# A change to a kernel

A Trainium2 kernel in Tile for eight cores. Each change is traced through the code before it is run; then its result is given, and at the end why.

## The inputs

From the reference program:

~~~python
kernel_name = 'mk_adaln_d1_jaxref_r8_4c51af'
~~~

The reference program's inputs, by name, type and shape, before any split over the cores:

~~~text
L0_attn_x: bfloat16 [1, 2048, 256]
L0_attn_in_proj_w: bfloat16 [1160, 256]
L0_attn_conv_w: bfloat16 [640, 4]
L0_attn_conv_b: bfloat16 [640]
L0_attn_dt_bias: bfloat16 [8]
L0_attn_A_log: bfloat16 [8]
L0_attn_D: bfloat16 [8]
L0_attn_norm_w: bfloat16 [512]
L0_attn_out_proj_w: bfloat16 [256, 512]
L0_ffn_router_w: bfloat16 [256, 64]
L0_ffn_router_bias: bfloat16 [64]
L0_ffn_wg: bfloat16 [64, 256, 64]
L0_ffn_wu: bfloat16 [64, 256, 64]
L0_ffn_wd: bfloat16 [64, 64, 256]
L0_ffn_swg: bfloat16 [2, 256, 256]
L0_ffn_swu: bfloat16 [2, 256, 256]
L0_ffn_swd: bfloat16 [2, 256, 256]
L0_c: bfloat16 [1, 256]
L0_wmod: bfloat16 [256, 1536]
~~~

## The kernel

This version passes the check below.

~~~python
import contextlib
import numpy as np
import ml_dtypes
import concourse.bass as bass
from concourse import mybir
from concourse.libnrt import PhysicalAddress
from concourse.replica_groups import get_dma_mask_from_physical, logical_to_physical_core_id
BF = mybir.dt.bfloat16
F32 = mybir.dt.float32
ACT = mybir.ActivationFunctionType
ALU = mybir.AluOpType
NC8 = 8
ALL = [list(range(NC8))]
def input_shard_spec():
    return {}
def _tables():
    i = np.arange(128)
    ident = np.eye(128, dtype=np.float32)
    U = (i[:, None] > i[None, :]).astype(np.float32)
    V = (i[:, None] <= i[None, :]).astype(np.float32)
    one = np.ones((128, 128), np.float32)
    dup = ident[:, 64:128]
    nhi = i % 16
    dm = (np.arange(16)[None, :] == nhi[:, None]).astype(np.float32)
    cb = np.concatenate([ident, dup, U, V, one, V, dm], axis=1).astype(ml_dtypes.bfloat16)
    core = np.zeros((NC8, 128, 130), np.float32)
    jj = i // 16
    for r in range(NC8):
        core[r, :, 0] = float(r > 0)
        core[r, :, 1] = (jj < r)
        for k in range(NC8):
            core[r, k, 2:130] = ((jj < k) & (k < r))
    return cb, core
def kernel(tc, ins, outs):
    nc = tc.nc
    cb_np, core_np = _tables()
    cb_d = nc.inline_tensor(cb_np, name="k_cb")
    core_d = nc.inline_tensor(core_np, name="k_core")
    out = outs[0]
    x_d = ins["L0_attn_x"]
    pools = []
    def mkpool(**kw):
        p = tc.tile_pool(**kw)
        pools.append(p)
        return p.__enter__()
    cst = mkpool(name="cst", bufs=1)
    wk = mkpool(name="wk", bufs=1)
    act_pool = mkpool(name="actp", bufs=12)
    sg_pool = mkpool(name="sgp", bufs=3)
    ps = mkpool(name="ps", bufs=6, space=bass.MemoryType.PSUM)
    pa = mkpool(name="pa", bufs=1, space=bass.MemoryType.PSUM)
    dr = mkpool(name="dr", bufs=1, space=bass.MemoryType.DRAM)
    def psum(shape, dt=F32):
        return ps.tile(shape, dt, tag="b", name="psb")
    V = nc.vector
    S = nc.scalar
    G = nc.gpsimd
    T = nc.tensor
    def mm(o, l, r, start, stop):
        return T.matmul(o, l, r, start=start, stop=stop)
    SY = nc.sync
    BID = mybir.EngineType
    stack = contextlib.ExitStack()
    stack.enter_context(tc.manual_schedule(engines={BID.PE, BID.DVE, BID.Activation, BID.SP, BID.Pool}))
    S.preload_act_table_set("natural_log_exp_and_others")
    cT = cst.tile([128, 2], BF, name="cT")
    S.dma_start(cT[:], ins["L0_c"][0, :].rearrange("(k p) -> p k", p=128))
    cw = cst.tile([128, 5, 4], BF, name="cw")
    S.dma_start(cw[:], ins["L0_attn_conv_w"][:, :].rearrange("(t p) k -> p t k", p=128))
    cbA = cst.tile([128, 192], BF, name="cbA")
    S.dma_start(cbA[:], cb_d[:, 0:192])
    ident = cbA[:, 0:128]
    identx = cbA[:, 0:192]
    wmod = cst.tile([128, 2, 1536], BF, name="wmod")
    wm_v = ins["L0_wmod"][:, :].rearrange("(k p) m -> p k m", p=128)
    win = cst.tile([128, 9, 256], BF, name="win")
    ipw = ins["L0_attn_in_proj_w"]
    pid = SY.partition_id()
    xt = wk.tile([128, 2, 256], BF, name="xt")
    SY.dma_start(xt[:], x_d[0, bass.ds(pid * 256, 256), :].rearrange("(t p) d -> p t d", p=128))
    xh = wk.tile([4, 256], BF, name="xh")
    SY.dma_start(xh[:], x_d[0, bass.ds((pid * 256 + 2044) % 2048, 4), :])
    SY.dma_start(win[:, 4:9, :], ipw[512:1152, :].rearrange("(t p) d -> p t d", p=128))
    wdtr = cst.tile([8, 256], BF, name="wdtr")
    SY.dma_start(wdtr[:], ipw[1152:1160, :])
    cbB = cst.tile([128, 528], BF, name="cbB")
    SY.dma_start(cbB[:], cb_d[:, 192:720])
    Ub = cbB[:, 0:128]
    Vb = cbB[:, 128:256]
    V1b = cbB[:, 128:384]
    maskG = cbB[:, 128:512]
    dm = cbB[:, 512:528]
    onesb = cbB[:, 256:384]
    SY.dma_start(win[:, 0:4, :], ipw[0:512, :].rearrange("(t p) d -> p t d", p=128))
    core = cst.tile([128, 130], F32, name="core")
    SY.dma_start(core[:], core_d[bass.ds(pid, 1), :, :].rearrange("a p c -> p (a c)"))
    flag = core[:, 0:1]
    valid = core[:, 1:2]
    sel = core[0:8, 2:130]
    SY.dma_start(wmod[:, :, 512:1536], wm_v[:, :, 512:1536])
    wor = cst.tile([128, 2, 512], BF, name="wor")
    SY.dma_start(wor[:], ins["L0_attn_out_proj_w"][:, :].rearrange("(t p) e -> p t e", p=128))
    rw = cst.tile([128, 2, 64], BF, name="rw")
    SY.dma_start(rw[:], ins["L0_ffn_router_w"][:, :].rearrange("(p k) e -> p k e", k=2))
    swg = cst.tile([128, 2, 2, 256], BF, name="swg")
    SY.dma_start(swg[:], ins["L0_ffn_swg"][:, :, :].rearrange("s (p k) h -> p s k h", k=2))
    swu = cst.tile([128, 2, 2, 256], BF, name="swu")
    SY.dma_start(swu[:], ins["L0_ffn_swu"][:, :, :].rearrange("s (p k) h -> p s k h", k=2))
    hv = cst.tile([128, 3, 8], BF, name="hv")
    G.dma_start(hv[:, 1, :], ins["L0_attn_A_log"][:].partition_broadcast(128))
    cbr = cst.tile([1, 640], BF, name="cbr")
    G.dma_start(cbr[:], ins["L0_attn_conv_b"][:].unsqueeze(0))
    G.dma_start(hv[:, 0, :], ins["L0_attn_dt_bias"][:].partition_broadcast(128))
    G.dma_start(wmod[:, :, 0:512], wm_v[:, :, 0:512])
    NCH = 8
    EC = 64 // NCH
    wgs, wus, wds = [], [], []
    for c in range(NCH):
        wgs.append(cst.tile([128, EC, 2, 64], BF, name=f"wg{c}"))
        wus.append(cst.tile([128, EC, 2, 64], BF, name=f"wu{c}"))
        wds.append(cst.tile([128, EC // 2, 256], BF, name=f"wd{c}"))
    def load_gu0(c):
        es = slice(c * EC, (c + 1) * EC)
        return [SY.dma_start(wgs[c][:], ins["L0_ffn_wg"][es, :, :].rearrange("e (p k) f -> p e k f", k=2))]
    def load_gu1(c):
        es = slice(c * EC, (c + 1) * EC)
        return [SY.dma_start(wus[c][:], ins["L0_ffn_wu"][es, :, :].rearrange("e (p k) f -> p e k f", k=2))]
    def load_gu(c):
        return load_gu0(c) + load_gu1(c)
    def load_d(c):
        es = slice(c * EC, (c + 1) * EC)
        return [SY.dma_start(wds[c][:], ins["L0_ffn_wd"][es, :, :].rearrange("(i a) f d -> (a f) i d", a=2))]
    acc = [pa.tile([128, 512], F32, name=f"acc{t}") for t in range(2)]
    warm = cst.tile([128, 512], BF, name="warm")
    V.memset(warm[:], 0.0)
    epsb = cst.tile([128, 2], F32, name="epsb")
    V.memset(epsb[:, 0:1], 1e-5)
    V.memset(epsb[:, 1:2], 1e-6)
    lw = wk.tile([128, 8, 112], BF, name="lw")
    V.memset(lw[:], 0.0)
    def dummy(n, cols=512):
        for _ in range(n):
            mm(acc[1][:, 0:cols], warm[:, 0:128], warm[:, 0:cols], True, True)
    def gated(d, name):
        tc.add_manual_dep(d.ins, name, mybir.DependencyInfo(mybir.DependencyClass.Sync, mybir.DependencyReason.DATA), reason="order")
    recvA = wk.tile([8, 8], F32, name="recvA")
    colA = tc.collective(replica_groups=ALL, shared_outs=[recvA[:]], sems=1)
    ccA = colA.__enter__()
    dummy(9)
    csl = cst.tile([128, 4, 2], F32, name="csl")
    S.activation(csl[:, 0, :], cT[:], ACT.Exp, scale=-1.0)
    V.tensor_scalar_add(csl[:, 1, :], csl[:, 0, :], 1.0)
    V.reciprocal(csl[:, 2, :], csl[:, 1, :])
    cs = cst.tile([128, 2], BF, name="cs")
    V.tensor_mul(cs[:], csl[:, 2, :], cT[:])
    csb = cst.tile([128, 2, 128], BF, name="csb")
    md = cst.tile([128, 12], F32, name="md")
    mdp = cst.tile([128, 4], F32, name="mdp")
    def modmm(m, mps):
        sec = m // 2
        for k in range(2):
            if sec in (3, 4):
                l = wmod[:, k, sec * 256 + (m % 2):(sec + 1) * 256:2]
            else:
                l = wmod[:, k, m * 128:(m + 1) * 128]
            mm(mps[:, m:m + 1], l, cs[:, k:k + 1], k == 0, k == 1)
    dg = cst.tile([128, 4, 4, 128], BF, name="dg")
    dgx = cst.tile([128, 4, 192], BF, name="dgx")
    cwf = cst.tile([128, 5, 4], F32, name="cwf")
    def mkdg(eng, ft, k):
        o, i = (dg[:, ft, k, :], ident) if ft < 4 else (dgx[:, k, :], identx)
        if eng is S:
            S.mul(o, i, cwf[:, ft, k:k + 1])
        else:
            eng.tensor_scalar_mul(o, i, cwf[:, ft, k:k + 1])
    V.tensor_copy(cwf[:], cw[:])
    for k in range(4):
        mkdg(V, 0, k)
    for k in range(4):
        mkdg(S, 1, k)
    for ft in (2, 3):
        for k in range(4):
            mkdg(G, ft, k)
    G.dma_start(hv[:, 2, :], ins["L0_attn_D"][:].partition_broadcast(128))
    nwT = cst.tile([128, 4], BF, name="nwT")
    G.dma_start(nwT[:], ins["L0_attn_norm_w"][:].rearrange("(t p) -> p t", p=128))
    rb = cst.tile([128, 64], BF, name="rb")
    G.dma_start(rb[:], ins["L0_ffn_router_bias"][:].partition_broadcast(128))
    G.tensor_copy(csb[:], cs[:].unsqueeze(2).to_broadcast([128, 2, 128]))
    An = cst.tile([128, 8], F32, name="An")
    S.activation(An[:], hv[:, 1, :], ACT.Exp)
    z = wk.tile([128, 2, 256], BF, name="z")
    zh = wk.tile([4, 256], BF, name="zh")
    st1 = wk.tile([128, 3, 6], F32, name="st1")
    ag1 = wk.tile([128, 3, 4], F32, name="ag1")
    winT = cst.tile([128, 2, 1160], BF, name="winT")
    wtp = [psum([128, 640], BF) for _ in range(2)]
    dummy(1)
    for kd in (1, 0):
        p = wtp[kd]
        for j, t in enumerate(range(4, 9)):
            T.transpose(p[:, j * 128:(j + 1) * 128], win[:, t, kd * 128:(kd + 1) * 128], ident)
    dummy(1)
    wdp = psum([128, 2, 8], BF)
    for kd in range(2):
        T.transpose(wdp[:, kd, :], wdtr[:, kd * 128:(kd + 1) * 128], ident[0:8, 0:8])
    V.bn_stats(st1[:, 0, :], xt[:, 0, :])
    V.bn_stats(st1[:, 1, :], xt[:, 1, :])
    V.bn_aggr(ag1[:, 0, 0:2], st1[:, 0, :])
    V.bn_aggr(ag1[:, 1, 0:2], st1[:, 1, :])
    V.bn_stats(st1[0:4, 2, :], xh[:])
    V.bn_aggr(ag1[0:4, 2, 0:2], st1[0:4, 2, :])
    S.activation(ag1[:, 0:2, 2], ag1[:, 0:2, 1], ACT.Ln, bias=epsb[:, 0:1])
    S.activation(ag1[:, 0:2, 3], ag1[:, 0:2, 2], ACT.Exp, scale=-0.5)
    S.activation(ag1[0:4, 2, 2:3], ag1[0:4, 2, 1:2], ACT.Ln, bias=epsb[0:4, 0:1])
    S.activation(ag1[0:4, 2, 3:4], ag1[0:4, 2, 2:3], ACT.Exp, scale=-0.5)
    V.tensor_copy(winT[:, 1, 512:1152], wtp[1][:])
    for t in range(2):
        V.tensor_scalar(z[:, t, :], xt[:, t, :], ag1[:, t, 0:1], ag1[:, t, 3:4], ALU.subtract, ALU.mult)
    V.tensor_scalar(zh[:], xh[:], ag1[0:4, 2, 0:1], ag1[0:4, 2, 3:4], ALU.subtract, ALU.mult)
    S.copy(winT[:, 0, 512:1152], wtp[0][:])
    onesr = cbB[0:1, 256:384]
    hT = wk.tile([128, 2, 260], BF, name="hT")
    mps = psum([128, 12])
    for m in range(4):
        modmm(m, mps)
    dummy(1)
    hp_ = [psum([128, 260], BF) for _ in range(2)]
    for t in range(2):
        for kd in range(2):
            T.transpose(hp_[kd][:, 4 + t * 128:4 + (t + 1) * 128], z[:, t, kd * 128:(kd + 1) * 128], ident)
    for kd in range(2):
        T.transpose(hp_[kd][:, 0:4], zh[:, kd * 128:(kd + 1) * 128], ident[0:4, 0:4])
    for t in range(2):
        if t:
            dummy(1)
        mm(acc[t][:], onesr, cbr[:, 0:512], True, False)
    V.tensor_scalar_add(mdp[:, 0:2], mps[:, 2:4], 1.0)
    V.tensor_copy(md[:, 0:4], mps[:, 0:4])
    V.tensor_copy(winT[:, :, 1152:1160], wdp[:])
    V.tensor_scalar(hT[:, 0, 0:260], hp_[0][:, 0:260], mdp[:, 0:1], md[:, 0:1], ALU.mult, ALU.add)
    S.activation(hT[:, 1, 0:260], hp_[1][:, 0:260], ACT.Identity, bias=md[:, 1:2], scale=mdp[:, 1:2])
    dps = psum([128, 2, 8])
    for t in range(2):
        for kd in range(2):
            mm(dps[:, t, :], hT[:, kd, 4 + t * 128:4 + (t + 1) * 128], winT[:, kd, 1152:1160], kd == 0, False)
        mm(dps[:, t, :], onesr, hv[0:1, 0, :], False, True)
    ub = wk.tile([128, 5, 260], BF, name="ub")
    up = {}
    def umm(ft):
        p = psum([128, 260])
        for kd in range(2):
            mm(p[:, 0:259], winT[:, kd, 512 + ft * 128:512 + (ft + 1) * 128], hT[:, kd, 1:260], kd == 0, kd == 1)
        up[ft] = p
    def uev(ft, eng):
        (S.copy if eng is S else V.tensor_copy)(ub[:, ft, 0:259], up[ft][:, 0:259])
    for ft in range(5):
        umm(ft)
    gate_p = []
    def gateT(kd):
        p = psum([128, 512], BF)
        for t in range(4):
            T.transpose(p[:, t * 128:(t + 1) * 128], win[:, t, kd * 128:(kd + 1) * 128], ident)
        gate_p.append(p)
    gateT(0)
    dtw = wk.tile([128, 6, 2, 8], F32, name="dtw")
    aH = wk.tile([128, 2, 8], BF, name="aH")
    S.activation(dtw[:, 1], dps[:], ACT.Abs)
    S.activation(dtw[:, 2], dtw[:, 1], ACT.Exp, scale=-1.0)
    S.activation(dtw[:, 3], dtw[:, 2], ACT.Ln, bias=1.0)
    for k in range(4):
        mkdg(V, 4, k)
    V.scalar_tensor_tensor(dtw[:, 4], dps[:], 0.0, dtw[:, 3], ALU.max, ALU.add)
    V.scalar_tensor_tensor(aH[:, 1::-1, :], dtw[:, 4], -1.0, An[:].unsqueeze(1).to_broadcast([128, 2, 8]), ALU.mult, ALU.mult)
    dt = dtw[:, 4]
    abf = aH[:, 1::-1, :]
    uev(0, S)
    uev(1, S)
    uev(2, S)
    uev(3, V)
    uev(4, V)
    def convx(t, fts):
        for ft in fts:
            for k in range(4):
                mm(acc[t][:, ft * 128:(ft + 1) * 128], ub[:, ft, t * 128 + k:t * 128 + k + 128], dg[:, ft, k, :], False, k == 3 and ft == 3)
    xs = wk.tile([128, 2, 512], BF, name="xs")
    xd = wk.tile([128, 2, 512], BF, name="xd")
    Bs = wk.tile([128, 2, 64], BF, name="Bs")
    eps_ = psum([128, 26])
    aHf = aH[:].rearrange("p a h -> p (a h)")
    mm(eps_[:, 0:16], Ub, aHf[:, 0:16], True, False)
    mm(eps_[:, 8:16], onesb, aHf[:, 0:8], False, False)
    mm(eps_[:, 16:24], onesb, aHf[:, 0:8], False, False)
    mm(eps_[:, 16:24], onesb, aHf[:, 8:16], False, False)
    for hh in range(2):
        mm(eps_[hh * 64:(hh + 1) * 64, 24:25], cbr[0:1, 576:640], onesr[:, 0:1], False, True)
    wE = wk.tile([128, 2, 2, 8], F32, name="wE")
    atot = wk.tile([1, 8], F32, name="atot")
    S.activation(wE[:, 0], eps_[:, 0:16].rearrange("p (a h) -> p a h", a=2), ACT.Exp)
    S.copy(atot[:], eps_[0:1, 16:24])
    gateT(1)
    S.preload_act_table_set("silu_and_others")
    (sA,) = ccA.sems
    iA = ccA.remote_dma_broadcast_einops(recvA[:], atot[:], remote_sem=sA, repeat="R p c -> S (R p) c")
    ccA.wait_inc(sA, iA, acquire=[recvA[:]])
    colA.__exit__(None, None, None)
    V.tensor_scalar_mul(ub[:, :, 0:3], ub[:, :, 0:3], flag)
    wgi = V.tensor_mul(wE[:, 1, ::-1, :], wE[:, 0], dt[:, ::-1, :])
    wgt = wE[:, 1]
    aU = wk.tile([128, 2, 8, 128], BF, name="aU")
    def mkaU(E, t):
        E.tensor_mul(aU[:, t], Ub.unsqueeze(1).to_broadcast([128, 8, 128]), abf[:, t, :].unsqueeze(2).to_broadcast([128, 8, 128]))
    mkaU(G, 0)
    V.tensor_copy(winT[:, 0, 0:512], gate_p[0][:])
    V.tensor_copy(winT[:, 1, 0:512], gate_p[1][:])
    convx(1, (0, 1, 2, 3))
    pB = psum([128, 2, 64])
    for t in range(2):
        for k in range(4):
            mm(pB[:, t, :], ub[:, 4, t * 128 + k:t * 128 + k + 128], dgx[:, k, 0:64], k == 0, False)
        mm(pB[:, t, :], onesr, cbr[:, 512:576], False, True)
    convx(0, (0, 1, 2, 3))
    def silux(t, hf):
        c = slice(hf * 256, hf * 256 + 256)
        S.activation(xs[:, t, c], acc[t][:, c], ACT.Silu)
    def mkxd(t, hf):
        c = slice(hf * 256, hf * 256 + 256)
        V.tensor_mul(xd[:, t, c].rearrange("p (h q) -> p h q", h=4), xs[:, t, c].rearrange("p (h q) -> p h q", h=4),
                     wgt[:, t, hf * 4:hf * 4 + 4].unsqueeze(2).to_broadcast([128, 4, 64]))
    cbC = cst.tile([128, 1], F32, name="cbC")
    V.tensor_copy(cbC[:], eps_[:, 24:25])
    dmv = cst.tile([128, 16], BF, name="dmv")
    V.tensor_scalar_mul(dmv[:], dm, valid)
    mkaU(V, 1)
    silux(1, 0)
    silux(1, 1)
    mkxd(1, 0)
    mkxd(1, 1)
    pC = psum([128, 256])
    for k in range(4):
        mm(pC[:], dgx[:, k, 64:192], ub[:, 4, k:k + 256], k == 0, k == 3)
    sg = wk.tile([128, 4, 256], BF, name="sg")
    sg_p = []
    for i2 in range(2):
        p = psum([128, 2, 256])
        for i in range(2):
            ft = i2 * 2 + i
            for kd in range(2):
                mm(p[:, i, :], winT[:, kd, ft * 128:(ft + 1) * 128], hT[:, kd, 4:260], kd == 0, kd == 1)
        sg_p.append(p)
    S.activation(Bs[:], pB[:], ACT.Silu)
    silux(0, 0)
    silux(0, 1)
    mkxd(0, 0)
    mkxd(0, 1)
    CT = wk.tile([128, 256], BF, name="CT")
    BT = wk.tile([64, 256], BF, name="BT")
    S.activation(CT[:], pC[:], ACT.Silu, bias=cbC[:, 0:1])
    for i2 in range(2):
        S.activation(sg[:, i2 * 2:i2 * 2 + 2, :], sg_p[i2][:], ACT.Silu)
    S.preload_act_table_set("natural_log_exp_and_others")
    mps2 = psum([128, 12])
    for m in range(4, 10):
        modmm(m, mps2)
    xdt = wk.tile([128, 2, 512], BF, name="xdt")
    xD = wk.tile([128, 2, 512], BF, name="xD")
    def mkx(o, t, w):
        G.tensor_mul(o[:, t, :].rearrange("p (h q) -> p h q", h=8), xs[:, t, :].rearrange("p (h q) -> p h q", h=8),
                     w.unsqueeze(2).to_broadcast([128, 8, 64]))
    mkx(xdt, 1, dt[:, 1, :])
    mkx(xD, 1, hv[:, 2, :])
    recvS = wk.tile([128, 4, 512], BF, name="recvS")
    colS = tc.collective(replica_groups=ALL, shared_outs=[recvS[:]], sems=1)
    ccS = colS.__enter__()
    mkx(xdt, 0, dt[:, 0, :])
    sp = psum([64, 512])
    for t in (1, 0):
        for hf in range(2):
            c = slice(hf * 256, hf * 256 + 256)
            mm(sp[:, c], Bs[:, t, :], xd[:, t, c], t == 1 and hf == 0, t == 0 and hf == 1)
    pBT = psum([64, 256], BF)
    for t in range(2):
        T.transpose(pBT[:, t * 128:(t + 1) * 128], Bs[:, t, :], ident)
    st_sb = wk.tile([64, 512], BF, name="st_sb")
    ev = V.tensor_copy(st_sb[:], sp[:])
    (sS,) = ccS.sems
    iS = ccS.remote_dma_broadcast_einops(recvS[:], st_sb[:], remote_sem=sS, repeat="R (b a) c -> S (R a) b c", sizes={"a": 16})
    ccS.wait_inc(sS, iS, acquire=[recvS[:]])
    colS.__exit__(None, None, None)
    swd = cst.tile([128, 4, 256], BF, name="swd")
    stream = []
    def push(ds, after=None):
        for d in ds:
            if len(stream) >= 3:
                gated(d, stream[-3].ins.name)
            if after is not None:
                gated(d, after.ins.name)
                after = None
            stream.append(d)
    push(load_gu(0), wgi)
    push(load_gu(1), ev)
    push([SY.dma_start(swd[:], ins["L0_ffn_swd"][:, :, :].rearrange("s (q p) d -> p (s q) d", p=128))])
    for c in range(2, NCH):
        push(load_gu(c))
        push(load_d(c - 2))
    for c in range(NCH - 2, NCH):
        push(load_d(c))
    V.tensor_copy(BT[:], pBT[:])
    mkx(xD, 0, hv[:, 2, :])
    wps = psum([128, 8])
    mm(wps[:], sel, recvA[:], True, True)
    wx = wk.tile([128, 8], F32, name="wx")
    S.activation(wx[:], wps[:], ACT.Exp)
    L0 = wk.tile([128, 8, 256], BF, name="L0")
    L1 = wk.tile([128, 8, 128], BF, name="L1")
    M0 = wk.tile([128, 8, 256], BF, name="M0")
    M1 = wk.tile([128, 8, 128], BF, name="M1")
    sdo = wk.tile([128, 4, 256], BF, name="sdo")
    Cp = wk.tile([128, 4, 256], BF, name="Cp")
    for i2 in range(2):
        p = psum([128, 2, 256])
        for j in range(2):
            i = i2 * 2 + j
            for hh in range(2):
                q = slice(hh * 64, (hh + 1) * 64)
                h = 2 * i + hh
                mm(p[q, j, :], abf[:, 0, h:h + 1].to_broadcast([128, 64]), V1b, True, False)
                mm(p[q, j, 128:256], abf[:, 1, h:h + 1].to_broadcast([128, 64]), Vb, False, True)
        S.activation(sdo[:, i2 * 2:i2 * 2 + 2, :], p[:], ACT.Exp)
    nwf = cst.tile([128, 4], F32, name="nwf")
    G.tensor_copy(nwf[:], nwT[:])
    gp = psum([128, 384])
    mm(gp[:, 0:256], BT[:, 0:128], CT[0:64, :], True, True)
    mm(gp[:, 256:384], BT[:, 128:256], CT[0:64, 128:256], True, True)
    Gm = wk.tile([128, 384], BF, name="Gm")
    V.tensor_mul(Gm[:], gp[:], maskG)
    V.tensor_copy(md[:, 4:10], mps2[:, 4:10])
    V.tensor_scalar_add(mdp[:, 2:4], md[:, 8:10], 1.0)
    ga = cst.tile([128, 3, 2], F32, name="ga")
    def clampg(o, t0, t1, src):
        V.tensor_scalar(t0, src, 0.0, 0.5, ALU.is_ge, ALU.subtract)
        V.scalar_tensor_tensor(t1, src, -1.0, src, ALU.mult, ALU.max)
        V.tensor_scalar(t1, t1, 0.25, 2.0, ALU.max, ALU.mult)
        V.tensor_mul(o, t0, t1)
    clampg(ga[:, 2, :], ga[:, 0, :], ga[:, 1, :], md[:, 4:6])
    dga = cst.tile([128, 2, 128], BF, name="dga")
    for kh in range(2):
        V.tensor_scalar_mul(dga[:, kh, :], ident, ga[:, 2, kh:kh + 1])
    V.tensor_mul(lw[:, :, 48:64], dmv[:].unsqueeze(1).to_broadcast([128, 8, 16]), wx[:].unsqueeze(2).to_broadcast([128, 8, 16]))
    for t in range(2):
        ts_ = slice(t * 128, (t + 1) * 128)
        G.tensor_mul(Cp[:, :, ts_], sdo[:, :, ts_], CT[:, ts_].unsqueeze(1).to_broadcast([128, 4, 128]))
    for hp in range(4):
        p = psum([128, 2, 256])
        for j in range(2):
            h = hp * 2 + j
            mm(p[:, j, :], aU[:, 0, h, :], V1b, True, False)
            mm(p[:, j, 128:256], abf[:, 1, h:h + 1].to_broadcast([128, 128]), Vb, False, True)
        S.activation(L0[:, hp * 2:hp * 2 + 2, :], p[:], ACT.Exp)
        if hp % 2:
            c = slice(hp * 2 - 2, hp * 2 + 2)
            V.tensor_mul(M0[:, c], L0[:, c], Gm[:, 0:256].unsqueeze(1).to_broadcast([128, 4, 256]))
    yps = [psum([128, 4, 128]) for _ in range(2)]
    sin_p = psum([128, 4, 64])
    sin = wk.tile([128, 4, 64], BF, name="sin")
    yf = wk.tile([128, 2, 4, 128], BF, name="yf")
    ysq = wk.tile([128, 2, 4, 128], BF, name="ysq")
    l1p = []
    for hq in range(2):
        p = psum([128, 4, 128])
        for j in range(4):
            mm(p[:, j, :], aU[:, 1, hq * 4 + j, :], Vb, True, True)
        S.activation(L1[:, hq * 4:hq * 4 + 4, :], p[:], ACT.Exp)
    woT = cst.tile([128, 4, 256], BF, name="woT")
    for i in range(4):
        for b in range(4):
            for hh in range(2):
                h = 2 * i + hh
                mm(sin_p[hh * 64:hh * 64 + 64, i, :], lw[:, h, 48 - b * 16:112 - b * 16], recvS[:, b, h * 64:(h + 1) * 64], b == 0, b == 3)
    V.tensor_copy(sin[:], sin_p[:])
    for t in range(2):
        for i in range(4):
            mm(yps[t][:, i, :], xD[:, t, i * 128:(i + 1) * 128], ident, i == 0, False)
    def ydiag(t, s_, m_):
        for i in range(4):
            for hh in range(2):
                h = i * 2 + hh
                mm(yps[t][hh * 64:(hh + 1) * 64, i, :], xdt[:, s_, h * 64:(h + 1) * 64], m_(h), False, False)
    def yoff(t):
        for i in range(4):
            for hh in range(2):
                q = slice(hh * 64, (hh + 1) * 64)
                mm(yps[t][q, i, :], sin[q, i, :], Cp[q, i, t * 128:(t + 1) * 128], False, i == 3)
    ydiag(0, 0, lambda h: M0[:, h, 0:128])
    yoff(0)
    wop = []
    for e2 in range(2):
        p = psum([128, 2, 256])
        for j in range(2):
            for kh in range(2):
                mm(p[:, j, kh * 128:(kh + 1) * 128], wor[:, kh, (e2 * 2 + j) * 128:(e2 * 2 + j + 1) * 128], dga[:, kh, :], j == 0 and kh == 0, j == 1 and kh == 1)
        wop.append(p)
    for e2 in range(2):
        for j in range(2):
            S.mul(woT[:, e2 * 2 + j, :], wop[e2][:, j, :], nwf[:, e2 * 2 + j:e2 * 2 + j + 1])
    for hq in range(2):
        c = slice(hq * 4, hq * 4 + 4)
        V.tensor_mul(M1[:, c], L1[:, c], Gm[:, 256:384].unsqueeze(1).to_broadcast([128, 4, 128]))
    V.tensor_mul(yf[:, 0], yps[0][:], sg[:, :, 0:128])
    V.tensor_mul(ysq[:, 0], yf[:, 0], yf[:, 0])
    ydiag(1, 0, lambda h: M0[:, h, 128:256])
    yoff_first = False
    ydiag(1, 1, lambda h: M1[:, h, :])
    yoff(1)
    V.tensor_mul(yf[:, 1], yps[1][:], sg[:, :, 128:256])
    V.tensor_mul(ysq[:, 1], yf[:, 1], yf[:, 1])
    z2 = wk.tile([128, 2, 256], BF, name="z2")
    rr = wk.tile([128, 2, 2], F32, name="rr")
    onec = onesb[:, 0:1]
    h2T = wk.tile([128, 2, 256], BF, name="h2T")
    st2 = wk.tile([128, 2, 6], F32, name="st2")
    ag2 = wk.tile([128, 2, 4], F32, name="ag2")
    x1 = wk.tile([128, 2, 256], F32, name="x1")
    op = [psum([128, 256]) for _ in range(2)]
    vps = [psum([128, 2]) for _ in range(2)]
    def vsum(t):
        for i in range(4):
            mm(vps[t][:, 0:1], ysq[:, t, i, :], onec, i == 0, i == 3)
    def oproj(t):
        for i in range(4):
            mm(op[t][:], yf[:, t, i, :], woT[:, i, :], i == 0, i == 3)
    def rstd(t):
        S.activation(rr[:, 0, t:t + 1], vps[t][:, 0:1], ACT.Ln, bias=epsb[:, 1:2], scale=1.0 / 512)
        S.activation(rr[:, 1, t:t + 1], rr[:, 0, t:t + 1], ACT.Exp, scale=-0.5)
    for t in range(2):
        vsum(t)
        oproj(t)
        rstd(t)
    def res(t):
        V.scalar_tensor_tensor(x1[:, t, :], op[t][:], rr[:, 1, t:t + 1], xt[:, t, :], ALU.mult, ALU.add)
    def rstd2(t):
        V.bn_aggr(ag2[:, t, 0:2], st2[:, t, :])
        S.activation(ag2[:, t, 2:3], ag2[:, t, 1:2], ACT.Ln, bias=epsb[:, 0:1])
        S.activation(ag2[:, t, 3:4], ag2[:, t, 2:3], ACT.Exp, scale=-0.5)
    res(0)
    V.bn_stats(st2[:, 0, :], x1[:, 0, :])
    res(1)
    rstd2(0)
    V.bn_stats(st2[:, 1, :], x1[:, 1, :])
    rstd2(1)
    for t in range(2):
        V.tensor_scalar(z2[:, t, :], x1[:, t, :], ag2[:, t, 0:1], ag2[:, t, 3:4], ALU.subtract, ALU.mult)
    dummy(8)
    h2p = [psum([128, 256], BF) for _ in range(2)]
    lps = [psum([128, 64]) for _ in range(2)]
    lb = [wk.tile([128, 4, 64], F32, name=f"lb{t}") for t in range(2)]
    sm = [wk.tile([128, 16], F32, name=f"sm{t}") for t in range(2)]
    cm = [wk.tile([128, 64], BF, name=f"cm{t}") for t in range(2)]
    for t in range(2):
        ts_ = slice(t * 128, (t + 1) * 128)
        for k in range(2):
            T.transpose(h2p[t][:, k * 128:(k + 1) * 128], z2[:, t, k::2], ident)
        dummy(1)
        V.tensor_scalar(h2T[:, 0, ts_], h2p[t][:, 0:128], mdp[:, 2:3], md[:, 6:7], ALU.mult, ALU.add)
        h2ev = S.activation(h2T[:, 1, ts_], h2p[t][:, 128:256], ACT.Identity, bias=md[:, 7:8], scale=mdp[:, 3:4])
    for t in range(2):
        ts_ = slice(t * 128, (t + 1) * 128)
        for k in range(2):
            mm(lps[t][:], h2T[:, k, ts_], rw[:, k, :], k == 0, k == 1)
        V.reduce_max(sm[t][:, 9:10], lps[t][:], axis=mybir.AxisListType.X, negate=True)
        S.activation(lb[t][:, 1, :], lps[t][:], ACT.Exp, bias=sm[t][:, 9:10])
    combT = wk.tile([64, 256], BF, name="combT")
    comb_d = dr.tile([64, 256], BF, name="comb_d")
    cbts = [wk.tile([128, 8, 256], BF, name=f"cbt{c}") for c in range(4)]
    NG = 18
    LAG = 8
    acts = {}
    pgu = {}
    def gu_mm(g):
        pg = psum([128, 2, 256])
        pu = psum([128, 2, 256])
        for (pp, sw, ws) in ((pg, swg, wgs), (pu, swu, wus)):
            for m in range(2):
                for k in range(2):
                    if g < 2:
                        for a in range(2):
                            mm(pp[a * 64:(a + 1) * 64, m, :], sw[:, g, k, m * 128 + a * 64:m * 128 + (a + 1) * 64], h2T[:, k, :], k == 0, k == 1)
                    else:
                        i = (g - 2) * 2 + m
                        c, r = divmod(i, EC // 2)
                        for a in range(2):
                            mm(pp[a * 64:(a + 1) * 64, m, :], ws[c][:, 2 * r + a, k, :], h2T[:, k, :], k == 0, k == 1)
        pgu[g] = (pg, pu)
    def gu_ew(g):
        pg, pu = pgu.pop(g)
        sgt = sg_pool.tile([128, 2, 256], BF, name="sgt")
        S.activation(sgt[:], pg[:], ACT.Silu)
        at = act_pool.tile([128, 2, 256], BF, name="at")
        V.tensor_mul(at[:], sgt[:], pu[:])
        acts[g] = at
    def scale(g):
        if g >= 2:
            at = acts[g]
            a2 = act_pool.tile([128, 2, 256], BF, name="a2", tag="a2", bufs=9)
            c, r = divmod((g - 2) * 2, 8)
            V.tensor_mul(a2[:], at[:], cbts[c][:, r:r + 2, :])
            acts[g] = a2
    def down(g, ts):
        at = acts[g]
        for t in ts:
            for m in range(2):
                if g < 2:
                    r = swd[:, g * 2 + m, :]
                else:
                    i = (g - 2) * 2 + m
                    c, q = divmod(i, EC // 2)
                    r = wds[c][:, q, :]
                for a in range(2):
                    mm(acc[t][a * 64:(a + 1) * 64, 0:256], at[:, m, t * 128 + a * 64:t * 128 + (a + 1) * 64], r, g == 0 and m == 0, g == NG - 1 and m == 1)
    gu_mm(0)
    gu_mm(1)
    for t in range(2):
        V.tensor_add(lb[t][:, 0, :], lps[t][:], rb[:])
        V.max(sm[t][:, 0:8], lb[t][:, 0, :])
    S.preload_act_table_set("silu_and_others")
    def combine(t):
        V.scalar_tensor_tensor(lb[t][:, 2, :], lb[t][:, 0, :], sm[t][:, 3:4], lb[t][:, 1, :], ALU.is_ge, ALU.mult, accum_out=sm[t][:, 10:11])
        V.reciprocal(sm[t][:, 11:12], sm[t][:, 10:11])
        V.tensor_scalar_mul(cm[t][:], lb[t][:, 2, :], sm[t][:, 11:12])
    combine(0)
    combine(1)
    gu_ew(0)
    gu_ew(1)
    gu_mm(2)
    cps = psum([64, 256], BF)
    for t in range(2):
        T.transpose(cps[:, t * 128:(t + 1) * 128], cm[t][:], ident)
    V.tensor_copy(combT[:], cps[:])
    G.dma_start(comb_d[:], combT[:])
    cv = comb_d[:, :].rearrange("(i a) t -> a i t", a=2)
    for c in range(4):
        for a in range(2):
            G.dma_start(cbts[c][a * 64:(a + 1) * 64, :, :], cv[a, c * 8:(c + 1) * 8, :].unsqueeze(0).to_broadcast([64, 8, 256]))
    gu_ew(2)
    gb = cst.tile([128, 4, 256], F32, name="gb")
    gath = wk.tile([128, 2, 8, 256], BF, name="gath")
    for r in range(8):
        gated(G.memset(gath[:, :, r, :], 0.0), h2ev.ins.name)
    for b in range(1, NG // 2):
        g0 = 2 * b
        if b > 1:
            gu_mm(g0)
        gu_mm(g0 + 1)
        dn = [g for g in (g0 - LAG, g0 - LAG + 1) if g >= 0]
        for g in dn:
            scale(g)
        if b == NG // 2 - 1:
            for g in range(NG - LAG, NG - LAG + 3):
                scale(g)
        if b > 1:
            gu_ew(g0)
        gu_ew(g0 + 1)
        for g in dn:
            down(g, (0, 1))
        if b == 2:
            gps = psum([128, 256])
            for k in range(2):
                mm(gps[:], csb[:, k, :], wmod[:, k, 1280:1536], k == 0, k == 1)
            V.tensor_copy(gb[:, 3, :], gps[:])
        if b == 3:
            clampg(gb[:, 2, :], gb[:, 0, :], gb[:, 1, :], gb[:, 3, :])
    rest = range(NG - LAG, NG)
    for g in range(NG - LAG + 3, NG):
        scale(g)
    o2 = [wk.tile([128, 256], BF, name=f"o2_{t}") for t in range(2)]
    of = wk.tile([128, 2, 256], F32, name="of")
    ov = out[0, :, :].rearrange("(r t p) d -> p t r d", r=8, p=128)
    def fin(t):
        V.tensor_mul(of[:, t, :], acc[t][:, 0:256], gb[:, 2, :])
        V.tensor_add(o2[t][:], of[:, t, :], x1[:, t, :])
    for g in rest:
        down(g, (0,))
    fin(0)
    for g in rest:
        down(g, (1,))
    fin(1)
    with tc.collective(replica_groups=ALL, shared_outs=[gath[:]], sems=2) as c2:
        for t in range(2):
            s2 = c2.sems[t]
            for arm in tc.SwitchCoreId([mybir.EngineType.Pool], n=128):
                r = arm.logical % 8
                base = arm.logical - r
                if r == 0:
                    tot = 0
                    for q in range(1, 8):
                        sp_ = logical_to_physical_core_id(base + q, 0)
                        tot += bin(get_dma_mask_from_physical(sp_, arm.pa.phys)).count("1")
                    if t == 0:
                        c2.wait_entry_barrier(synchronizes=[gath[:]])
                    c2.wait_inc(s2, tot, acquire=[gath[:, t]])
                else:
                    dphys = logical_to_physical_core_id(base, 0)
                    dpa = PhysicalAddress.from_phys(dphys)
                    mask = get_dma_mask_from_physical(arm.pa.phys, dphys)
                    c2.remote_dma(gath[:, t, r, :], o2[t][:], remote_sem=s2,
                                  pid=dpa.pnc, routing_id=dpa.rid, dma_engine_mask=mask)
    for t in range(2):
        nc.sync.dma_start(ov[:, t, 0], o2[t][:])
        nc.sync.dma_start(ov[:, t, 1:8], gath[:, t, 1:8])
    stack.close()
    for p in reversed(pools):
        p.__exit__(None, None, None)
~~~

## The check

Each version is built for the chip and then run in the instruction-level simulator with its race detector on. The run must end, and the outputs must be finite and agree with the reference within bounds. A version can fail by a data race, a semaphore race, a deadlock, NaN or inf, wrong values, a read of memory that it has not written, or a refusal by the build. The simulator fills memory that was never written with NaN and refuses most reads of bytes that still belong to an earlier tile. Tile gives a tile its slot at its first write; tiles of one tag take their slots in the order in which the code first writes them, while other ready work may be reordered; a deadlock over slots is found when the kernel is built. The race detector takes semaphore waits and drains, with what follows from them, as order. Queue order serves between TensorE's matmuls and transposes, except in the row-tile case below; on another engine it does not order a compute instruction's write after an earlier compute instruction's read, whatever the distance. It also counts as data races, when nothing orders them, two engines on one PSUM bank and 32-partition quadrant, reads included; two matmuls from different row tiles of one tiling mode into one bank and quadrant; and two Pool instructions in which different Q7 cores both read or both write the same 16 partitions, the cores being counted from each operand's start partition. A wait on an engine's compute instruction covers its earlier compute instructions. Most reads of SBUF or PSUM bytes last written under another tensor's name are refused, padding included.

## Change 1, to the kernel above

~~~diff
--- before.py
+++ after.py
@@ -398,8 +398,9 @@
                 after = None
             stream.append(d)
     push(load_gu(0), wgi)
-    push(load_gu(1), ev)
     push([SY.dma_start(swd[:], ins["L0_ffn_swd"][:, :, :].rearrange("s (q p) d -> p (s q) d", p=128))])
+    push(load_gu0(1))
+    push(load_gu1(1), ev)
     for c in range(2, NCH):
         push(load_gu(c))
         push(load_d(c - 2))
@@ -460,6 +461,9 @@
         if hp % 2:
             c = slice(hp * 2 - 2, hp * 2 + 2)
             V.tensor_mul(M0[:, c], L0[:, c], Gm[:, 0:256].unsqueeze(1).to_broadcast([128, 4, 256]))
+    gath = wk.tile([128, 2, 8, 256], BF, name="gath")
+    for r in range(8):
+        G.memset(gath[:, :, r, :], 0.0)
     yps = [psum([128, 4, 128]) for _ in range(2)]
     sin_p = psum([128, 4, 64])
     sin = wk.tile([128, 4, 64], BF, name="sin")
@@ -472,6 +476,16 @@
             mm(p[:, j, :], aU[:, 1, hq * 4 + j, :], Vb, True, True)
         S.activation(L1[:, hq * 4:hq * 4 + 4, :], p[:], ACT.Exp)
     woT = cst.tile([128, 4, 256], BF, name="woT")
+    wop = []
+    for e2 in range(2):
+        p = acc[e2][:].rearrange("p (j c) -> p j c", j=2)
+        for j in range(2):
+            for kh in range(2):
+                mm(p[:, j, kh * 128:(kh + 1) * 128], wor[:, kh, (e2 * 2 + j) * 128:(e2 * 2 + j + 1) * 128], dga[:, kh, :], j == 0 and kh == 0, j == 1 and kh == 1)
+        wop.append(p)
+    for e2 in range(2):
+        for j in range(2):
+            S.mul(woT[:, e2 * 2 + j, :], wop[e2][:, j, :], nwf[:, e2 * 2 + j:e2 * 2 + j + 1])
     for i in range(4):
         for b in range(4):
             for hh in range(2):
@@ -480,7 +494,8 @@
     V.tensor_copy(sin[:], sin_p[:])
     for t in range(2):
         for i in range(4):
-            mm(yps[t][:, i, :], xD[:, t, i * 128:(i + 1) * 128], ident, i == 0, False)
+            for a in range(2):
+                mm(yps[t][a * 64:(a + 1) * 64, i, :], xD[:, t, i * 128 + a * 64:i * 128 + (a + 1) * 64], ident, i == 0, False)
     def ydiag(t, s_, m_):
         for i in range(4):
             for hh in range(2):
@@ -491,29 +506,6 @@
             for hh in range(2):
                 q = slice(hh * 64, (hh + 1) * 64)
                 mm(yps[t][q, i, :], sin[q, i, :], Cp[q, i, t * 128:(t + 1) * 128], False, i == 3)
-    ydiag(0, 0, lambda h: M0[:, h, 0:128])
-    yoff(0)
-    wop = []
-    for e2 in range(2):
-        p = psum([128, 2, 256])
-        for j in range(2):
-            for kh in range(2):
-                mm(p[:, j, kh * 128:(kh + 1) * 128], wor[:, kh, (e2 * 2 + j) * 128:(e2 * 2 + j + 1) * 128], dga[:, kh, :], j == 0 and kh == 0, j == 1 and kh == 1)
-        wop.append(p)
-    for e2 in range(2):
-        for j in range(2):
-            S.mul(woT[:, e2 * 2 + j, :], wop[e2][:, j, :], nwf[:, e2 * 2 + j:e2 * 2 + j + 1])
-    for hq in range(2):
-        c = slice(hq * 4, hq * 4 + 4)
-        V.tensor_mul(M1[:, c], L1[:, c], Gm[:, 256:384].unsqueeze(1).to_broadcast([128, 4, 128]))
-    V.tensor_mul(yf[:, 0], yps[0][:], sg[:, :, 0:128])
-    V.tensor_mul(ysq[:, 0], yf[:, 0], yf[:, 0])
-    ydiag(1, 0, lambda h: M0[:, h, 128:256])
-    yoff_first = False
-    ydiag(1, 1, lambda h: M1[:, h, :])
-    yoff(1)
-    V.tensor_mul(yf[:, 1], yps[1][:], sg[:, :, 128:256])
-    V.tensor_mul(ysq[:, 1], yf[:, 1], yf[:, 1])
     z2 = wk.tile([128, 2, 256], BF, name="z2")
     rr = wk.tile([128, 2, 2], F32, name="rr")
     onec = onesb[:, 0:1]
@@ -521,54 +513,86 @@
     st2 = wk.tile([128, 2, 6], F32, name="st2")
     ag2 = wk.tile([128, 2, 4], F32, name="ag2")
     x1 = wk.tile([128, 2, 256], F32, name="x1")
-    op = [psum([128, 256]) for _ in range(2)]
-    vps = [psum([128, 2]) for _ in range(2)]
+    gb = cst.tile([128, 4, 256], F32, name="gb")
     def vsum(t):
         for i in range(4):
-            mm(vps[t][:, 0:1], ysq[:, t, i, :], onec, i == 0, i == 3)
+            for a in range(2):
+                q = slice(a * 64, (a + 1) * 64)
+                mm(acc[t][q, 320:321], ysq[:, t, i, q], onec, i == 0, i == 3)
     def oproj(t):
         for i in range(4):
-            mm(op[t][:], yf[:, t, i, :], woT[:, i, :], i == 0, i == 3)
+            for a in range(2):
+                q = slice(a * 64, (a + 1) * 64)
+                mm(op[t][q, :], yf[:, t, i, q], woT[:, i, :], i == 0, i == 3)
     def rstd(t):
-        S.activation(rr[:, 0, t:t + 1], vps[t][:, 0:1], ACT.Ln, bias=epsb[:, 1:2], scale=1.0 / 512)
+        S.activation(rr[:, 0, t:t + 1], acc[t][:, 320:321], ACT.Ln, bias=epsb[:, 1:2], scale=1.0 / 512)
         S.activation(rr[:, 1, t:t + 1], rr[:, 0, t:t + 1], ACT.Exp, scale=-0.5)
-    for t in range(2):
-        vsum(t)
-        oproj(t)
-        rstd(t)
     def res(t):
         V.scalar_tensor_tensor(x1[:, t, :], op[t][:], rr[:, 1, t:t + 1], xt[:, t, :], ALU.mult, ALU.add)
+        V.bn_stats(st2[:, t, :], x1[:, t, :])
+        V.bn_aggr(ag2[:, t, 0:2], st2[:, t, :])
     def rstd2(t):
-        V.bn_aggr(ag2[:, t, 0:2], st2[:, t, :])
         S.activation(ag2[:, t, 2:3], ag2[:, t, 1:2], ACT.Ln, bias=epsb[:, 0:1])
         S.activation(ag2[:, t, 3:4], ag2[:, t, 2:3], ACT.Exp, scale=-0.5)
-    res(0)
-    V.bn_stats(st2[:, 0, :], x1[:, 0, :])
-    res(1)
-    rstd2(0)
-    V.bn_stats(st2[:, 1, :], x1[:, 1, :])
-    rstd2(1)
-    for t in range(2):
+    def mkz(t):
         V.tensor_scalar(z2[:, t, :], x1[:, t, :], ag2[:, t, 0:1], ag2[:, t, 3:4], ALU.subtract, ALU.mult)
-    dummy(8)
+    def trz(t):
+        for k in range(2):
+            T.transpose(h2p[t][:, k * 128:(k + 1) * 128], z2[:, t, k::2], ident)
+    def logits(t):
+        for k in range(2):
+            for a in range(2):
+                q = slice(a * 64, (a + 1) * 64)
+                mm(acc[t][q, 256:320], h2T[:, k, t * 128 + a * 64:t * 128 + (a + 1) * 64], rw[:, k, :], k == 0, k == 1)
+    def expl(t):
+        V.reduce_max(sm[t][:, 9:10], acc[t][:, 256:320], axis=mybir.AxisListType.X, negate=True)
+        S.activation(lb[t][:, 1, :], acc[t][:, 256:320], ACT.Exp, bias=sm[t][:, 9:10])
+    def idle(n):
+        for _ in range(n):
+            mm(acc[1][:, 0:256], warm[:, 0:128], warm[:, 0:256], True, True)
+    ydiag(0, 0, lambda h: M0[:, h, 0:128])
+    yoff(0)
+    ydiag(1, 0, lambda h: M0[:, h, 128:256])
+    for hq in range(2):
+        c = slice(hq * 4, hq * 4 + 4)
+        V.tensor_mul(M1[:, c], L1[:, c], Gm[:, 256:384].unsqueeze(1).to_broadcast([128, 4, 128]))
+    V.tensor_mul(yf[:, 0], yps[0][:], sg[:, :, 0:128])
+    V.tensor_mul(ysq[:, 0], yf[:, 0], yf[:, 0])
+    ydiag(1, 1, lambda h: M1[:, h, :])
+    yoff(1)
+    op = [psum([128, 256]) for _ in range(2)]
+    oproj(0)
+    vsum(0)
+    V.tensor_mul(yf[:, 1], yps[1][:], sg[:, :, 128:256])
+    V.tensor_mul(ysq[:, 1], yf[:, 1], yf[:, 1])
+    oproj(1)
+    vsum(1)
+    rstd(0)
+    rstd(1)
     h2p = [psum([128, 256], BF) for _ in range(2)]
-    lps = [psum([128, 64]) for _ in range(2)]
     lb = [wk.tile([128, 4, 64], F32, name=f"lb{t}") for t in range(2)]
     sm = [wk.tile([128, 16], F32, name=f"sm{t}") for t in range(2)]
     cm = [wk.tile([128, 64], BF, name=f"cm{t}") for t in range(2)]
-    for t in range(2):
-        ts_ = slice(t * 128, (t + 1) * 128)
-        for k in range(2):
-            T.transpose(h2p[t][:, k * 128:(k + 1) * 128], z2[:, t, k::2], ident)
-        dummy(1)
-        V.tensor_scalar(h2T[:, 0, ts_], h2p[t][:, 0:128], mdp[:, 2:3], md[:, 6:7], ALU.mult, ALU.add)
-        h2ev = S.activation(h2T[:, 1, ts_], h2p[t][:, 128:256], ACT.Identity, bias=md[:, 7:8], scale=mdp[:, 3:4])
-    for t in range(2):
-        ts_ = slice(t * 128, (t + 1) * 128)
-        for k in range(2):
-            mm(lps[t][:], h2T[:, k, ts_], rw[:, k, :], k == 0, k == 1)
-        V.reduce_max(sm[t][:, 9:10], lps[t][:], axis=mybir.AxisListType.X, negate=True)
-        S.activation(lb[t][:, 1, :], lps[t][:], ACT.Exp, bias=sm[t][:, 9:10])
+    res(0)
+    V.scalar_tensor_tensor(x1[:, 1, :], op[1][:], rr[:, 1, 1:2], xt[:, 1, :], ALU.mult, ALU.add)
+    rstd2(0)
+    mkz(0)
+    V.bn_stats(st2[:, 1, :], x1[:, 1, :])
+    V.bn_aggr(ag2[:, 1, 0:2], st2[:, 1, :])
+    rstd2(1)
+    for k in range(2):
+        mm(acc[0][:, 0:256], csb[:, k, :], wmod[:, k, 1280:1536], k == 0, k == 1)
+    idle(5)
+    trz(0)
+    idle(1)
+    V.tensor_scalar(h2T[:, 0, 0:128], h2p[0][:, 0:128], mdp[:, 2:3], md[:, 6:7], ALU.mult, ALU.add)
+    V.tensor_scalar(h2T[:, 1, 0:128], h2p[0][:, 128:256], mdp[:, 3:4], md[:, 7:8], ALU.mult, ALU.add)
+    mkz(1)
+    S.copy(gb[:, 3, :], acc[0][:, 0:256])
+    logits(0)
+    V.tensor_scalar(h2T[:, 0, 128:256], h2p[1][:, 0:128], mdp[:, 2:3], md[:, 6:7], ALU.mult, ALU.add)
+    S.activation(h2T[:, 1, 128:256], h2p[1][:, 128:256], ACT.Identity, bias=md[:, 7:8], scale=mdp[:, 3:4])
+    expl(0)
     combT = wk.tile([64, 256], BF, name="combT")
     comb_d = dr.tile([64, 256], BF, name="comb_d")
     cbts = [wk.tile([128, 8, 256], BF, name=f"cbt{c}") for c in range(4)]
@@ -576,21 +600,24 @@
     LAG = 8
     acts = {}
     pgu = {}
-    def gu_mm(g):
-        pg = psum([128, 2, 256])
-        pu = psum([128, 2, 256])
+    def gu_mm(g, ts=(0, 256)):
+        if g not in pgu:
+            if g == 3:
+                pgu[g] = tuple(acc[t][:].rearrange("p (m c) -> p m c", m=2) for t in range(2))
+            else:
+                pgu[g] = (psum([128, 2, 256]), psum([128, 2, 256]))
+        pg, pu = pgu[g]
+        c_ = slice(*ts)
         for (pp, sw, ws) in ((pg, swg, wgs), (pu, swu, wus)):
             for m in range(2):
                 for k in range(2):
-                    if g < 2:
-                        for a in range(2):
-                            mm(pp[a * 64:(a + 1) * 64, m, :], sw[:, g, k, m * 128 + a * 64:m * 128 + (a + 1) * 64], h2T[:, k, :], k == 0, k == 1)
-                    else:
-                        i = (g - 2) * 2 + m
-                        c, r = divmod(i, EC // 2)
-                        for a in range(2):
-                            mm(pp[a * 64:(a + 1) * 64, m, :], ws[c][:, 2 * r + a, k, :], h2T[:, k, :], k == 0, k == 1)
-        pgu[g] = (pg, pu)
+                    for a in range(2):
+                        if g < 2:
+                            l = sw[:, g, k, m * 128 + a * 64:m * 128 + (a + 1) * 64]
+                        else:
+                            c, r = divmod((g - 2) * 2 + m, EC // 2)
+                            l = ws[c][:, 2 * r + a, k, :]
+                        mm(pp[a * 64:(a + 1) * 64, m, c_], l, h2T[:, k, c_], k == 0, k == 1)
     def gu_ew(g):
         pg, pu = pgu.pop(g)
         sgt = sg_pool.tile([128, 2, 256], BF, name="sgt")
@@ -617,39 +644,50 @@
                     r = wds[c][:, q, :]
                 for a in range(2):
                     mm(acc[t][a * 64:(a + 1) * 64, 0:256], at[:, m, t * 128 + a * 64:t * 128 + (a + 1) * 64], r, g == 0 and m == 0, g == NG - 1 and m == 1)
-    gu_mm(0)
-    gu_mm(1)
-    for t in range(2):
-        V.tensor_add(lb[t][:, 0, :], lps[t][:], rb[:])
+    gu_mm(0, (0, 128))
+    gu_mm(1, (0, 128))
+    trz(1)
+    gu_mm(0, (128, 256))
+    gu_mm(1, (128, 256))
+    logits(1)
+    expl(1)
+    S.preload_act_table_set("silu_and_others")
+    def top(t):
+        V.tensor_add(lb[t][:, 0, :], acc[t][:, 256:320], rb[:])
         V.max(sm[t][:, 0:8], lb[t][:, 0, :])
-    S.preload_act_table_set("silu_and_others")
     def combine(t):
         V.scalar_tensor_tensor(lb[t][:, 2, :], lb[t][:, 0, :], sm[t][:, 3:4], lb[t][:, 1, :], ALU.is_ge, ALU.mult, accum_out=sm[t][:, 10:11])
         V.reciprocal(sm[t][:, 11:12], sm[t][:, 10:11])
         V.tensor_scalar_mul(cm[t][:], lb[t][:, 2, :], sm[t][:, 11:12])
-    combine(0)
-    combine(1)
+    for t in range(2):
+        top(t)
+    for t in range(2):
+        combine(t)
+    gu_mm(2)
+    gu_mm(3)
     gu_ew(0)
     gu_ew(1)
-    gu_mm(2)
     cps = psum([64, 256], BF)
     for t in range(2):
         T.transpose(cps[:, t * 128:(t + 1) * 128], cm[t][:], ident)
     V.tensor_copy(combT[:], cps[:])
     G.dma_start(comb_d[:], combT[:])
     cv = comb_d[:, :].rearrange("(i a) t -> a i t", a=2)
+    gu_ew(2)
+    clampg(gb[:, 2, :], gb[:, 0, :], gb[:, 1, :], gb[:, 3, :])
+    gu_ew(3)
+    def pre(E, w):
+        E.tensor_mul(w[:], w[:], gb[:, 2, :].unsqueeze(1).to_broadcast([128, 4, 256]))
+    pre(G, swd)
     for c in range(4):
         for a in range(2):
             G.dma_start(cbts[c][a * 64:(a + 1) * 64, :, :], cv[a, c * 8:(c + 1) * 8, :].unsqueeze(0).to_broadcast([64, 8, 256]))
-    gu_ew(2)
-    gb = cst.tile([128, 4, 256], F32, name="gb")
-    gath = wk.tile([128, 2, 8, 256], BF, name="gath")
-    for r in range(8):
-        gated(G.memset(gath[:, :, r, :], 0.0), h2ev.ins.name)
-    for b in range(1, NG // 2):
+        pre(G, wds[c])
+    pre(G, wds[4])
+    pre(G, wds[5])
+    for b in range(2, NG // 2):
         g0 = 2 * b
-        if b > 1:
-            gu_mm(g0)
+        gu_mm(g0)
         gu_mm(g0 + 1)
         dn = [g for g in (g0 - LAG, g0 - LAG + 1) if g >= 0]
         for g in dn:
@@ -657,27 +695,21 @@
         if b == NG // 2 - 1:
             for g in range(NG - LAG, NG - LAG + 3):
                 scale(g)
-        if b > 1:
-            gu_ew(g0)
+        gu_ew(g0)
         gu_ew(g0 + 1)
         for g in dn:
             down(g, (0, 1))
-        if b == 2:
-            gps = psum([128, 256])
-            for k in range(2):
-                mm(gps[:], csb[:, k, :], wmod[:, k, 1280:1536], k == 0, k == 1)
-            V.tensor_copy(gb[:, 3, :], gps[:])
-        if b == 3:
-            clampg(gb[:, 2, :], gb[:, 0, :], gb[:, 1, :], gb[:, 3, :])
     rest = range(NG - LAG, NG)
     for g in range(NG - LAG + 3, NG):
         scale(g)
+        if g == NG - 4:
+            pre(V, wds[6])
+        if g == NG - 2:
+            pre(V, wds[7])
     o2 = [wk.tile([128, 256], BF, name=f"o2_{t}") for t in range(2)]
-    of = wk.tile([128, 2, 256], F32, name="of")
     ov = out[0, :, :].rearrange("(r t p) d -> p t r d", r=8, p=128)
     def fin(t):
-        V.tensor_mul(of[:, t, :], acc[t][:, 0:256], gb[:, 2, :])
-        V.tensor_add(o2[t][:], of[:, t, :], x1[:, t, :])
+        V.tensor_add(o2[t][:], acc[t][:, 0:256], x1[:, t, :])
     for g in rest:
         down(g, (0,))
     fin(0)
~~~

### Trace

Step 1. The diff in order.
- Stream: `swd` is now pushed second. `load_gu0(1)` and `load_gu1(1)` are pushed apart, with `ev` gating only the latter.
- `gath` and its eight Pool memsets move up after the `hp` loop and lose the `h2ev` gate.
- `wop` moves up and writes the two `acc` banks as [128, 2, 256] views.
- The `xD` matmuls into `yps` are split into 64-column halves.
- `vps` and `lps` disappear: `acc[t]` column 320 holds the variance and columns 256:320 hold the logits.
- `gb` is allocated earlier. The attention tail, norm and transposes are reordered through helpers `mkz`, `trz`, `logits`, `expl` and `idle`.
- The gate product goes to `acc[0][:, 0:256]`, and `S.copy` evacuates it into `gb[:, 3, :]`.
- `gu_mm` takes a token range, and g = 3 uses the `acc` banks.
- `pre` multiplies `swd` and the `wds` tiles by the gate. `fin` loses its multiply, and `of` is removed.

Step 2. The stream. `push` ties each DMA to `stream[-3]`. The list runs wg0, wu0, swd, wg1, wu1, wg2 and so on. The fourth, wg1, waits on wg0; wu1 waits on wu0 and on `ev`. `ev` is a vector copy that needs no streamed weight, so no cycle arises. `swd` is declared before the pushes, so its name exists.

Step 3. `wop` in `acc`. The earlier readers of `acc` are the `silux` calls, traced before these writes, so tracked WAR waits apply. For each e2 the first matmul (j = 0, kh = 0) starts and clears the bank's bits. The others find clear bits on their own columns and overwrite, or add where kh = 1 follows kh = 0. `dga` and `wor` are written earlier, and `nwf` too. `S.mul` reads each half before `vsum` writes column 320. The values are right.

Step 4. `yps` halves. For i = 0 both a = 0 and a = 1 start, each clearing two different quadrants (partitions 0-63 and 64-127). For i = 1..3 no start is set, the bits are clear, and the matmul overwrites. The pattern then accumulates with `ydiag` and `yoff` as before.

Step 5. Variance and logits sharing a bank. `vsum(t)` is a complete four-matmul group at column 320 before any later start in that bank. `idle` starts groups in `acc[1][:, 0:256]`. Could that destroy the variance? A start clears bits, not data, outside its own columns, as the Trainium skill's PSUM page says. `rstd(1)` reads column 320 and is traced before `idle(5)`, so the engines are also ordered on that bank. Column 320 survives.

Step 6. The new norm sequence, in trace order. `res(0)` gives `x1[:, 0]`; `rstd2(0)` and `mkz(0)` give `z2[:, 0]`. `idle(5)` and `trz(0)` then write `h2p[0]`. Two `V.tensor_scalar` calls read `h2p[0]` into `h2T[:, 0, 0:128]` and `h2T[:, 1, 0:128]`. `mkz(1)` makes `z2[:, 1]`, and `logits(0)` reads the first 128 tokens of `h2T`. Token tile 0 is in order.

Step 7. Token tile 1. Next come
`V.tensor_scalar(h2T[:, 0, 128:256], h2p[1][:, 0:128], ...)` and
`S.activation(h2T[:, 1, 128:256], h2p[1][:, 128:256], ...)`.
Who wrote `h2p[1]` before them? The tile comes from `h2p = [psum([128, 256], BF) for _ in range(2)]`, which writes nothing. Its only writer is `trz(1)`, since `trz` is just a definition until called. The calls are `trz(0)` after `idle(5)`, and `trz(1)` after `gu_mm(1, (0, 128))`. The latter stands well below both reads, after `expl(0)` and the tile declarations.

Step 8. Could scheduling close this? Dependencies are recorded as instructions are traced. The two reads find no earlier writer of `h2p[1]`, so no RAW edge to `trz(1)` exists. The later transposes instead become writes after those reads. `manual_schedule` covers PE, DVE, Activation, SP and Pool; nothing printed adds an edge from the transposes to the reads, and `gated` is not used here. The tensor engine is a separate stream, but the only relation implied is the opposite one. The tile gets its slot only at its first write, so the reads touch a tile that has neither data nor a slot of its own. Whatever bank they address holds unwritten bytes or another tile's bytes.

Step 9. Consequence if the reads ran: `h2T[:, :, 128:256]` would carry garbage into `gu_mm(0, (128, 256))` and `logits(1)`. The evacuation is not repeated after `trz(1)`, so the transposed second tile is never consumed.

Step 10. Remaining places. PSUM slots, six in tag "b": `h2p[0]`, pg0, pu0, pg1, pu1 and `h2p[1]` come to six. `op` is released by the `x1` operations. `gu_mm(2)` needs two slots, which the `h2p` readers release. `cps` comes after `gu_ew(0)` and `gu_ew(1)`, which release four. No further slot cycle shows.

Step 11. `gu_mm(3)` overwrites `acc` in full. `top` and `expl` of both tiles, readers of 256:320, are traced earlier; `S.copy` of the gate too. `gu_ew(3)` reads before `down(0, ...)` starts `acc` at b = 4. That closes.

Step 12. `pre`. `swd` and `wds[c]` are [128, 4, 256], matching the broadcast of `gb[:, 2, :]`. All operands are SBUF, legal for Pool. `wds[6]` serves i = 24..27, that is g = 14 and 15, and is scaled at g = 14 before `down(g, (0,))` of the rest. `wds[7]` is scaled at g = 16, also before. `swd` is scaled before `down(0)`. The gate is folded exactly once per weight, so `fin` without the multiply agrees up to rounding.

Step 13. Weighing. The `h2p[1]` reads before `trz(1)` are certain on every schedule, as they follow from trace order. The forecast is a refused read of never-written or foreign PSUM bytes. A stop in the build over a tile without a slot is a weaker alternative, and NaN would be the later sign of the same fault.

Verdict before the run: it reads memory that it has not written, or goes out of bounds (chance of passing: 4 in 100).

### Result

The version read memory that it had not written, or went out of bounds.

~~~text
concourse.bass_interp.WorkerFailure: Worker process crashed during simulation: 1 (exit code 1), 2 (exit code 1), 3 (exit code 1), 4 (exit code 1), 5 (exit code 1), 6 (exit code 1), 7 (exit code 1), 8 (exit code 1)
Worker 1 raised RuntimeError: Attempt to read data for psum tensor psb_770 (id: 41) accessed memory that's potentially conflicting with
- psb_730 (line 54, id: 39)
(The other workers' errors are in this exception's `raised`, and on stderr.)
~~~

## Trying a fix

Steps 7 and 8 found it: psb_770 (id 41) is likely `h2p[1]`, read before `trz(1)` writes it, and psb_730 (id 39) is the tile whose memory the read hit; line 54 belongs to psb_730. Both evacuations must follow `trz(1)` and precede `gu_mm(0, (128, 256))`.

~~~diff
--- before.py
+++ after.py
@@ -591,6 +591,4 @@
     S.copy(gb[:, 3, :], acc[0][:, 0:256])
     logits(0)
-    V.tensor_scalar(h2T[:, 0, 128:256], h2p[1][:, 0:128], mdp[:, 2:3], md[:, 6:7], ALU.mult, ALU.add)
-    S.activation(h2T[:, 1, 128:256], h2p[1][:, 128:256], ACT.Identity, bias=md[:, 7:8], scale=mdp[:, 3:4])
     expl(0)
     combT = wk.tile([64, 256], BF, name="combT")
@@ -648,4 +646,6 @@
     gu_mm(1, (0, 128))
     trz(1)
+    V.tensor_scalar(h2T[:, 0, 128:256], h2p[1][:, 0:128], mdp[:, 2:3], md[:, 6:7], ALU.mult, ALU.add)
+    S.activation(h2T[:, 1, 128:256], h2p[1][:, 128:256], ACT.Identity, bias=md[:, 7:8], scale=mdp[:, 3:4])
     gu_mm(0, (128, 256))
     gu_mm(1, (128, 256))
~~~

Both reads now find the transposes as their writer, and the second-half matmuls and `logits(1)` find finished `h2T` columns. The six slots still suffice: `op` is released by the `x1` operations, and both `h2p` tiles before `gu_mm(2)`. No engine waits on its own later work. The remaining risk is a fault that the first one hid in the shared `acc` banks or in the folded gate, whose recounts show none. Chance of passing: 85 in 100.

The patched version passed the check.

The run confirms the cause: with both evacuations after `trz(1)`, the refused read is gone and the values agree; the patched version was not run on a chip. The patch cures the fault, since `h2T[:, :, 128:256]` now takes the transposed second tile. It gives up no part of the change and adds only the order that the data needs. Moving the call `trz(1)` up instead, between `mkz(1)` and the two evacuations, would also put the writer above the reads; that was not run.

## Why change 1 failed

Dependencies follow the order in which the code traces instructions, and the `psum(...)` call that makes a tile writes nothing. A read traced above the tile's only writer therefore has no producer to wait for, and that writer becomes a write after it. Before the change one loop over `t` issued both transposes of `h2p[t]` above its two evacuations, so each read found its writer.

A chip would be harmed too (not run): by the code's own order, `h2T` would take whatever the bank held, giving wrong values for the second 128 tokens.

The trace in hindsight. The forecast was right. Steps 7 and 8 decided it.

Step 3 is false in "or add where kh = 1 follows kh = 0": `kh` selects the output columns `kh * 128:(kh + 1) * 128`, so each of the four matmuls writes its own columns and none adds. Its conclusion, that the values are right, stands.

Step 5 miscounts: `vsum(t)` issues eight matmuls, a group of four in each half of the partitions. Its conclusion stands.

Step 6 is false in saying that `idle(5)` writes `h2p[0]`: `idle` writes `acc[1][:, 0:256]`, and only `trz(0)` writes `h2p[0]`. This is harmless.

Step 10 is false in that readers release `h2p[1]`: in the failing version its last access is the write in `trz(1)`. In the patched version the two evacuations come last and release it before `gu_mm(2)`.

The result settles the doubt of step 13: the kernel was built and the read was refused in simulation, as another tile's bytes.

To carry over. When a change splits a loop over tiles into helpers and interleaves the calls, find for each read the call that writes the bytes it takes and check that this call stands above the read; the `psum(...)` line is no write.
